# A change to a kernel

A Trainium2 kernel in raw Bass. Each change is traced through the code before it is run; then its result is given, and at the end why.

## The inputs

From the reference program:

~~~python
kernel_name = 'mk_perceiver_d1_seqx_r8_d5b9d4'
~~~

The reference program's inputs, by name, type and shape:

~~~text
x: float32 [16, 64, 256]
ctx_2048: float32 [16, 1601, 256]
L0_xattn_ln_w: float32 [256]
L0_xattn_ln_b: float32 [256]
L0_xattn_wq: float32 [2048, 256]
L0_xattn_wq_scale: float32 []
L0_xattn_q_in_scale: float32 [256]
L0_xattn_wqx: float32 [2048, 256]
L0_xattn_wqx_scale: float32 []
L0_xattn_qx_in_scale: float32 [256]
L0_xattn_wk: float32 [1024, 256]
L0_xattn_wk_scale: float32 []
L0_xattn_k_in_scale: float32 [256]
L0_xattn_wv: float32 [1024, 256]
L0_xattn_wv_scale: float32 []
L0_xattn_v_in_scale: float32 [256]
L0_xattn_w_kv_x: float32 [2048, 256]
L0_xattn_qln_w: float32 [128]
L0_xattn_qln_b: float32 [128]
L0_xattn_kln_w: float32 [128]
L0_xattn_kln_b: float32 [128]
L0_xattn_qxln_w: float32 [128]
L0_xattn_qxln_b: float32 [128]
L0_xattn_kxln_w: float32 [128]
L0_xattn_kxln_b: float32 [128]
L0_xattn_wproj: float32 [256, 4096]
L0_xattn_proj_w_scale: float32 []
L0_xattn_proj_in_scale: float32 []
L0_xattn_proj_smooth: float32 [4096]
L0_attn_attn_norm_w: float32 [256]
L0_attn_ffn_norm_w: float32 [256]
L0_attn_qkv_w: float32 [768, 256]
L0_attn_o_w: float32 [256, 256]
L0_attn_ffn_up_w: float32 [1024, 256]
L0_attn_ffn_down_w: float32 [256, 512]
L0_ffn_gate_w: float32 [704, 256]
L0_ffn_up_w: float32 [704, 256]
L0_ffn_down_w: float32 [256, 704]
L0_ffn_gate_s: float32 [704]
L0_ffn_up_s: float32 [704]
L0_ffn_down_s: float32 [256]
~~~

## The kernel

This version passes the check below. Parts that the changes do not touch are left out, as marked.

~~~python
from contextlib import ExitStack
import numpy as np
import concourse.bass as bass
from concourse import mybir
ALU = mybir.AluOpType
ACT = mybir.ActivationFunctionType
F32 = mybir.dt.float32
F16 = mybir.dt.float16
BF16 = mybir.dt.bfloat16
I32 = mybir.dt.int32
U16 = mybir.dt.uint16
X = mybir.AxisListType.X
P = 128
B, S, C = 16, 64, 256
KC = C // P
G, HPG, D = 8, 2, 128
NH = G * HPG
BT = P // S
TILES = B // BT
T = B * S
L = 1601
CH = -(-L // P)
LP = CH * P
EPS = 1e-5
FP8_MAX = 448.0
FP8_MIN_NORMAL = 2.0 ** -6
FP8_ROUND = 1.5 * 2.0 ** 20
# ... lines 28 to 30 left out
SOFTMAX_SCALE = float(D) ** -0.5
class Chain:
    def __init__(self, eng, sem, total, turn, base=0):
        self.eng, self.sem, self.total, self.turn, self.base, self.n = eng, sem, total, turn, base, 0
    def done(self, ins):
        ins.then_inc(self.sem, 1)
        self.n += 1
        self.eng.wait_ge(self.sem, self.turn * self.total + self.base + self.n)
    def end(self):
        assert self.n == self.total, self.n
# ... lines 41 to 47 left out
def products(pe, out, lhs, rhs, start, stop, parts=((0, 0), (0, 1), (1, 0))):
    for n, (i, j) in enumerate(parts):
        last = pe.matmul(out, lhs[i], rhs[j], start=start and n == 0, stop=stop and n == len(parts) - 1)
    return last
EXACT_LEFT = ((0, 0), (0, 1))
def project_queries_and_self_attend(nc, a, scr_q, scr_core):
    with ExitStack() as ctx:
        def sb(name, shape, dt=F32):
            return ctx.enter_context(nc.sbuf_tensor("a_" + name, shape, dt))
        def sem(name):
            used.append(ctx.enter_context(nc.semaphore("a_" + name)))
            return used[-1]
# ... lines 60 to 62 left out
        NHEADS = 40
# ... lines 64 to 70 left out
        yb = sb("yb", [P, 2048], BF16)
        eb = sb("eb", [P, 2048], U16)
        yf = sb("yf", [P, 2048])
        mg = sb("mg", [P, 2048])
        raw = sb("raw", [P, NHEADS, D])
# ... lines 76 to 80 left out
        kT = sb("kT", [P, 2, BT, G, S], F16)
# ... lines 82 to 84 left out
        pt = sb("pt", [P, 2, 2 * G, P], F16)
        catc = sb("catc", [P, NH, P], F16)
        ident = sb("ident", [P, P])
        vec = sb("vec", [P, KC, 6])
        hv = sb("hv", [P, 8])
# ... lines 90 to 97 left out
        rs = sb("rs", [P, NHEADS])
        negmr = sb("negmr", [P, NHEADS])
        mx = sb("mx", [P, 2 * G])
        pr = ctx.enter_context(nc.psum_tensor("a_pr", [P, 4, 512], F32))
        tr = ctx.enter_context(nc.psum_tensor("a_tr", [P, 4, 512], F32))
# ... lines 103 to 109 left out
        passed = sem("passed")
# ... lines 111 to 132 left out
        probs_ready = sem("probs_ready")
        pthi_ready = sem("pthi_ready")
        ptlo_ready = sem("ptlo_ready")
# ... lines 136 to 142 left out
        HU = 10
        def exists(t, u):
            return u[0] != "t" or not (isinstance(t, int) and t == TILES - 1)
# ... lines 146 to 210 left out
        ACT_ORDER = [("v", 0), ("v", 1), ("x", 0), ("x", 1), ("t", 0), ("t", 1), ("t", 2), ("t", 3), ("e", 0), ("e", 1),
                     ("p", 0), ("p", 1), ("p", 2), ("p", 3), ("t", 4), ("t", 5), ("e", 2), ("e", 3),
                     ("t", 6), ("t", 7), ("e", 4), ("e", 5), ("t", 8), ("t", 9), ("e", 6), ("e", 7), ("e", 8), ("e", 9)]
# ... lines 214 to 387 left out
        def _(pe):
# ... lines 389 to 406 left out
            def fill(t, u):
# ... lines 408 to 410 left out
                if kind == "t":
# ... lines 412 to 415 left out
                    for i in range(4):
                        last = pe.transpose(tr[:, bank, i * P:(i + 1) * P], raw[:, 4 * j + i, :], ident[:])
                elif kind == "s":
                    pe.wait_ge(parts_ready, (t + 1) * HU)
                    for i in range(8):
                        g, b = 4 * j + i // 2, i % 2
                        last = products(pe, tr[:, bank, i * S:(i + 1) * S],
                                        [qT[:, n, b, g * P:(g + 1) * P] for n in range(2)],
                                        [kT[:, n, b, g, :] for n in range(2)], True, True)
                elif kind == "p":
                    pe.wait_ge(probs_ready, t * 2 + j // 2 + 1)
                    for i in range(4):
                        last = pe.transpose(tr[:, bank, i * P:(i + 1) * P], pp[:, 4 * j + i, :], ident[:])
                else:
                    pe.wait_ge(vlo_ready, t * 2 + 2)
                    pe.wait_ge(ptlo_ready, t * 4 + j + 1)
                    for i in range(4):
                        g = 2 * j + i // 2
                        last = products(pe, tr[:, bank, i * P:(i + 1) * P],
# ... lines 435 to 583 left out
def cross_attend(nc, a, scr_q, scr_x, used):
    SPT = 8
# ... lines 586 to 594 stand in the diff
        def sem(name):
            return ctx.enter_context(nc.semaphore("x_" + name))
# ... lines 597 to 635 stand in the diff
        ready = sem("ready")
# ... lines 637 to 650 stand in the diff
        ss_ready = sem("ss_ready")
# ... lines 652 to 669 stand in the diff
        onT_filled = sem("onT_filled")
        onThi_ready = sem("onThi_ready")
# ... lines 672 to 675 left out
        cat_ready = sem("cat_ready")
        xstored = sem("xstored")
        def first(t):
# ... lines 679 to 720 stand in the diff
        def tp_bank(j, o):
            return (j * len(TP_STEP) + TP_STEP.index(o)) % TPB
        def wait_tp(pe, t, j, o):
            n = j * len(TP_STEP) + TP_STEP.index(o) - TPB
            while n >= 0 or not first(t):
# ... lines 726 to 748 stand in the diff
            for s in used:
                sp.sem_clear(s)
            def load_weights(n):
                sp.dma_start(wst[n], a["w_kv_xT"].rearrange("(k p) n -> k p n", p=P)[n % 2, :, (n // 2) * 1024:(n // 2 + 1) * 1024]
                             ).then_inc(wst_ready[n], 16)
            def load_rows(b, half):
                dst = stage[:, half, 0:(7 if half == 0 else 5) * C].rearrange("p (c n) -> p c n", n=C)
                src = a["ctx"][bass.ds(b, 1)].rearrange("o l n -> (o l) n")
                lo, hi = (0, 7) if half == 0 else (7, 12)
# ... lines 758 to 792 stand in the diff
                        load_q(t, 1)
                    if j == 2 and not first(t):
                        store(t - 1)
# ... lines 796 to 805 stand in the diff
            tile(TILES - 1)
            store(TILES - 1)
            sp.wait_ge(xstored, TILES * 16)
        @block.gpsimd
        def _(gp):
            gp.memset(ident[:], 0.0).then_inc(ident_ready, 1)
# ... lines 812 to 874 stand in the diff
            tile(TILES - 1)
        @block.scalar
        def _(act):
            def parts_of_weights(n):
                dst = (wk, wv)[n // 2]
# ... lines 880 to 882 left out
                    act.wait_ge(wst_ready[n], 16)
                act.activation(dst[:, 0, n % 2], wst[n], ACT.Copy, scale=WSCALE).then_inc(kraw_ready, 1)
# ... lines 885 to 944 stand in the diff
                        part(t, j, o)
            tile(0)
            with act.Fori(1, TILES - 1) as t:
                tile(t)
            tile(TILES - 1)
            for o in (("oa", -2), ("oa", -1)):
# ... lines 951 to 971 stand in the diff
                pe.wait_ge(kn_ready, JK * 2 + (1 if i < A_CH // 2 else 2))
                cs = chunks(i)
                for g in range(2):
                    for n, c in enumerate(cs):
                        w = g * len(cs) + n
                        ins = pe.transpose(tp[:, bank, w * P:(w + 1) * P], kn[:, 2 * c + g, :], ident[:])
                ins.then_inc(tr_filled, 1)
            def part(t, j, o):
                if not exists(t, j, o):
# ... lines 981 to 986 stand in the diff
                if kind == "m":
# ... lines 988 to 1015 stand in the diff
                        if not (first(t) and lg == 0):
# ... lines 1017 to 1027 stand in the diff
                elif kind == "oa":
                    pe.wait_ge(on_ready, J * 2 + o[1] + 1)
                    for k in range(KC):
                        ins = pe.transpose(tp[:, bank, k * P:(k + 1) * P], on[:, o[1] % 2, k * P:(k + 1) * P], ident[:])
                    ins.then_inc(onT_filled, 1)
                elif kind == "ob":
                    g = ((j * 2 + o[1]) % G)
                    pe.wait_ge(onT_ready, J * 2 + o[1] + 1)
                    if first(t) and j < 2:
                        pe.wait_ge(wk_ready, 4)
                    for k in range(KC):
                        ins = products(pe, tp[:, bank, 0:P], [wv[:, p, k, g * D:(g + 1) * D] for p in range(2)],
                                       [onT[:, p, k * P:(k + 1) * P] for p in range(2)], k == 0, k == KC - 1)
                    ins.then_inc(xo_filled, 1)
            for i in range(KU):
# ... lines 1043 to 1049 stand in the diff
                for j in range(SPT):
                    for o in ORDER:
# ... lines 1052 to 1056 left out
            for o in [("oa", -2), ("ob", -2)] + [("pv", -1, i) for i in range(4)] + [("oa", -1), ("ob", -1)]:
                part(TILES - 1, SPT, o)
        @block.vector
# ... lines 1060 to 1068 stand in the diff
                v.wait_ge(wst_ready[n], 16)
                if n < 2:
# ... lines 1071 to 1074 left out
                    v.tensor_tensor(w3, w3, wm[:].unsqueeze(2).to_broadcast([P, G, D]), ALU.subtract).then_inc(setup, 1)
                v.wait_ge(kraw_ready, n + 1)
                v.scalar_tensor_tensor(dst[:, 1, n % 2], wst[n], WSCALE, dst[:, 0, n % 2], ALU.mult, ALU.subtract
                                       ).then_inc(wk_ready, 1)
            SETUP_K = 4
            v.wait_ge(ready, 32)
# ... lines 1081 to 1086 stand in the diff
                v.tensor_reduce(ss[:, 4 * i:4 * i + n], sq[:, (jk * KU + i) % 2, 0:n * D].rearrange("p (n d) -> p n d", d=D),
                                X, ALU.add).then_inc(ss_ready, 1)
            K_OPS = 1 + RSQRT_OPS
            def root(JK, n):
                if n == 0:
                    v.wait_ge(ss_ready, (JK + 1) * KU)
# ... lines 1093 to 1104 left out
            def normalise(JK, half):
                if half == 0:
                    v.wait_ge(k_chain, SETUP_K + (JK + 1) * K_OPS)
                    if not (isinstance(JK, int) and JK < 1):
                        v.wait_ge(tr_filled, JK * KU)
                lo, hi = (0, 2 * A_CH) if half == 0 else (2 * A_CH, 2 * CH)
# ... lines 1111 to 1116 stand in the diff
                J = t * SPT + j
                kind = o[0]
                if kind == "norm":
# ... lines 1120 to 1147 stand in the diff
                    v.wait_ge(onThi_ready, J * 2 + o[1] + 1)
                    v.tensor_tensor(onT[:, 1], tp[:, tp_bank(j, o), 0:C], onT[:, 0], ALU.subtract).then_inc(onT_ready, 1)
                elif kind == "ob":
                    g = (j * 2 + o[1]) % G
                    v.wait_ge(xo_filled, J * 2 + o[1] + 1)
# ... lines 1153 to 1158 left out
            def quantise(t, J, j, n):
                slot = (j // SPB + 1) % 2
                if n == 0:
                    v.wait_ge(y_ready, (J - 1) * 2)
                else:
                    v.wait_ge(q_chain, 2 + (t * BT + j // SPB - 1) * QUANT + n)
# ... lines 1165 to 1173 stand in the diff
                    if not slot:
                        v.wait_ge(xstored, 16 * t)
                    v.tensor_tensor(catx[:].rearrange("p h (b s) -> p b h s", b=BT)[:, slot],
                                    y[:, slot].rearrange("p (h s) -> p h s", s=S), yf[:].rearrange("p (h s) -> p h s", s=S),
                                    ALU.subtract).then_inc(cat_ready, 1)
                    return
# ... lines 1180 to 1185 stand in the diff
                if JK == 0:
                    normalise(0, 0)
                    normalise(0, 1)
            def tile(t):
                for j in range(SPT):
                    for o in DVE_ORDER:
                        part(t, j, o)
            tile(0)
# ... lines 1194 to 1200 stand in the diff
def finish(nc, a, scr_core, scr_x, out):
    HD = C // NH
    NB = 8
    BL = S // NB
# ... lines 1205 to 1209 left out
    with ExitStack() as ctx:
        def sb(name, shape, dt=F32):
            return ctx.enter_context(nc.sbuf_tensor("f_" + name, shape, dt))
        def sem(name):
            return ctx.enter_context(nc.semaphore("f_" + name))
# ... lines 1215 to 1229 left out
        ident = sb("ident", [P, P])
# ... lines 1231 to 1239 left out
        pj = sb("pj", [P, 2, C])
# ... lines 1241 to 1253 left out
        sc = sb("sc", [P, 2, BL, NH])
# ... lines 1255 to 1260 left out
        ps = ctx.enter_context(nc.psum_tensor("f_ps", [P, 2, 4, 512], F32))
        vec_ready = sem("vec_ready")
        tw_ready = sem("tw_ready")
        passed = sem("passed")
# ... lines 1265 to 1283 left out
        ctx_ready, ctxT_filled, ctxT_ready, o_done = lanes("ctx_ready"), lanes("ctxT_filled"), lanes("ctxT_ready"), lanes("o_done")
# ... lines 1285 to 1299 left out
        def _(sp):
# ... lines 1301 to 1321 left out
            def store(it, lane):
                sp.wait_ge(out_ready[lane], it + 1)
                sp.dma_start(out.rearrange("(t p) c -> t p c", p=P)[bass.ds(it * 2 + lane, 1)].rearrange("o p c -> (o p) c"),
                             hf[:, lane, 0:C]).then_inc(stored[lane], 16)
# ... lines 1326 to 1732 left out
    scr_x = nc.dram_tensor("scr_x", (TILES, P, NH * P), F16, kind="Internal").ap()
# ... lines 1734 to 1792 left out
~~~

## The check

Each version is built for the chip and then run in the instruction-level simulator with its race detector on. The run must end, and the outputs must be finite and agree with the reference within bounds. A version can fail by a data race, a semaphore race, a deadlock, NaN or inf, wrong values, a read of memory that it has not written, or a refusal by the build. The simulator fills memory that was never written with NaN and refuses most reads of bytes that still belong to an earlier tile.

## Change 1, to the kernel above

~~~diff
--- before.py
+++ after.py
@@ -586,9 +586,8 @@
     SPB = SPT // BT
     STEPS = SPB * B
     KU = 7
-    REM = L - 1536
     A_CH = 4
-    TPB = 3
+    TPB = 2
     with ExitStack() as ctx:
         def sb(name, shape, dt=F32):
             return ctx.enter_context(nc.sbuf_tensor("x_" + name, shape, dt))
@@ -597,39 +596,40 @@
         wk = sb("wk", [P, 2, KC, G * D], F16)
         wv = sb("wv", [P, 2, KC, G * D], F16)
         stage = sb("stage", [P, 2, 7 * C])
-        ctxT = sb("ctxT", [P, 2, 2, KC, LP], F16)
+        ctxT = sb("ctxT", [P, 2, 2, CH * KC, P], F16)
         ctxp = sb("ctxp", [P, 2, 2, CH, C], F16)
         kraw = sb("kraw", [P, 2 * CH, D])
         kn = sb("kn", [P, 2 * CH, D])
         wst = [kraw[:, 8 * n:8 * n + 8].rearrange("p n d -> p (n d)") for n in range(3)] + [
             kn[:, 0:8].rearrange("p n d -> p (n d)")]
         sq = sb("sq", [P, 2, 512])
-        kf = sb("kf", [P, 4, 512])
         kT = sb("kT", [P, 2, 2, 2, LP], F16)
-        pb = sb("pb", [P, 2, LP])
-        pt = sb("pt", [P, 2, 2, LP], F16)
+        pb = sb("pb", [P, 2, L])
+        ph = sb("ph", [P, 2, 2, LP], F16)
+        pt = sb("pt", [P, 2, 2, CH, P], F16)
         qs = sb("qs", [P, BT, 2, NH * S], F16)
         on = sb("on", [P, 2, C])
         onT = sb("onT", [P, 2, C], F16)
         y = sb("y", [P, 2, NH * S])
         yb = sb("yb", [P, NH * S], BF16)
-        eb = sb("eb", [P, NH * S], U16)
+        eb = [y[:, slot].bitcast(U16)[:, 0:NH * S] for slot in range(2)]
         yf = sb("yf", [P, NH * S])
         catx = sb("catx", [P, NH, P], F16)
         ident = sb("ident", [P, P])
         hv = sb("hv", [P, 8])
+        kb = sb("kb", [P, 2], F16)
+        qb = sb("qb", [P, 2, G])
         smooth = sb("smooth", [P, 2 * NH])
         wm = sb("wm", [P, G])
         ss = sb("ss", [P, 2 * CH])
         rk = sb("rk", [P, 2 * CH])
         tk = sb("tk", [P, 2 * CH])
-        srem = sb("srem", [P, 2, REM])
         m1 = sb("m1", [P, 2])
         m2 = sb("m2", [P, 2])
         negm = sb("negm", [P, 2])
         ls = sb("ls", [P, 2, 2])
         rl = sb("rl", [P, 2])
-        s3 = ctx.enter_context(nc.psum_tensor("x_s3", [P, 1536], F32))
+        s4 = ctx.enter_context(nc.psum_tensor("x_s4", [P, 2048], F32))
         ox = ctx.enter_context(nc.psum_tensor("x_ox", [P, 512], F32))
         kc = ctx.enter_context(nc.psum_tensor("x_kc", [P, 512], F32))
         tp = ctx.enter_context(nc.psum_tensor("x_tp", [P, TPB, 512], F32))
@@ -637,14 +637,16 @@
         wst_ready = [sem(f"wst_ready{n}") for n in range(4)]
         setup = sem("setup")
         wk_ready = sem("wk_ready")
+        kb_ready = sem("kb_ready")
         pads_ready = sem("pads_ready")
         passed = sem("passed")
+        passed_sp = sem("passed_sp")
         ident_ready = sem("ident_ready")
         q_ready = [sem("q_ready0"), sem("q_ready1")]
         stage_ready = [sem("stage_ready0"), sem("stage_ready1")]
         ctx_hi = sem("ctx_hi")
         ctx_ready = sem("ctx_ready")
-        ctxT_ready = sem("ctxT_ready")
+        ctxT_ready = [sem("ctxT_ready0"), sem("ctxT_ready1")]
         kc_filled = sem("kc_filled")
         kraw_ready = sem("kraw_ready")
         sq_ready = sem("sq_ready")
@@ -652,18 +654,17 @@
         k_chain = sem("k_chain")
         kn_ready = sem("kn_ready")
         tr_filled = sem("tr_filled")
-        kf_ready = sem("kf_ready")
         khi_ready = sem("khi_ready")
         kT_ready = sem("kT_ready")
-        sr_filled = sem("sr_filled")
-        sr_ready = sem("sr_ready")
+        qb_filled = sem("qb_filled")
+        qb_ready = sem("qb_ready")
         sc_done = sem("sc_done")
         m_chain = sem("m_chain")
         negm_ready = sem("negm_ready")
         probs_ready = sem("probs_ready")
-        pt_filled = sem("pt_filled")
-        pthi_ready = sem("pthi_ready")
-        ptlo_ready = sem("ptlo_ready")
+        phi_ready = sem("phi_ready")
+        plo_ready = sem("plo_ready")
+        pt_ready = [sem("pt_ready0"), sem("pt_ready1")]
         pv_done = sem("pv_done")
         o_chain = sem("o_chain")
         on_ready = sem("on_ready")
@@ -679,42 +680,40 @@
             return isinstance(t, int) and t == 0
         def last(t):
             return isinstance(t, int) and t == TILES - 1
-        ORDER = [("m", 0), ("sr", 0), ("sc", 0), ("pv", -1, 0), ("pv", -1, 1), ("tr", 0), ("oa", -2), ("m", 1),
-                 ("tr", 1), ("ob", -2), ("pt", 0, 0), ("pv", -1, 2), ("pt", 0, 1), ("m", 2), ("tr", 2), ("pt", 0, 2),
-                 ("pv", -1, 3), ("pt", 0, 3), ("m", 3), ("tr", 3), ("sr", 1), ("sc", 1), ("m", 4), ("pv", 0, 0),
-                 ("tr", 4), ("oa", -1), ("pv", 0, 1), ("m", 5), ("tr", 5), ("ob", -1), ("tr", 6), ("pv", 0, 2),
-                 ("pt", 1, 0), ("m", 6), ("pt", 1, 1), ("pt", 1, 2), ("pv", 0, 3), ("pt", 1, 3)]
-        ACT_ORDER = [("sr", 0), ("m", 0), ("tr", 0), ("oa", -2), ("exp", 0), ("m", 1), ("tr", 1), ("pt", 0, 0),
-                     ("pt", 0, 1), ("m", 2), ("tr", 2), ("pt", 0, 2), ("pt", 0, 3), ("m", 3), ("tr", 3), ("sr", 1),
-                     ("m", 4), ("tr", 4), ("oa", -1), ("exp", 1), ("m", 5), ("tr", 5), ("tr", 6), ("pt", 1, 0),
-                     ("m", 6), ("pt", 1, 1), ("pt", 1, 2), ("pt", 1, 3)]
-        DVE_ORDER = [("norm", 0), ("max", 0), ("oa", -2), ("norm", 1), ("m", 0), ("m", 1), ("ob", -2), ("quant", 0),
-                     ("pt", 0, 0), ("pt", 0, 1), ("quant", 1), ("m", 2), ("pt", 0, 2), ("on", -1), ("pt", 0, 3),
-                     ("quant", 2), ("m", 3), ("max", 1), ("quant", 3), ("m", 4), ("oa", -1), ("m", 5), ("quant", 4),
-                     ("ob", -1), ("pt", 1, 0), ("m", 6), ("rs", 0), ("rs", 1), ("rs", 2), ("pt", 1, 1), ("rs", 3),
-                     ("rs", 4), ("pt", 1, 2), ("rs", 5), ("rs", 6), ("on", 0), ("rs", 7), ("rs", 8), ("pt", 1, 3),
-                     ("rs", 9), ("rs", 10)]
-        TP_KINDS = ("sr", "tr", "pt", "oa", "ob")
+        ORDER = [("qb",), ("sc", 0), ("m", 0), ("oa", -2), ("pv", -1, 0), ("tr", 0), ("ob", -2), ("m", 1),
+                 ("pv", -1, 1), ("tr", 1), ("sc", 1), ("m", 2), ("pv", -1, 2), ("pv", -1, 3), ("tr", 2), ("m", 3),
+                 ("tr", 3), ("m", 4), ("oa", -1), ("tr", 4), ("m", 5), ("ob", -1), ("tr", 5), ("m", 6), ("tr", 6),
+                 ("pv", 0, 0), ("pv", 0, 1), ("pv", 0, 2), ("pv", 0, 3)]
+        ACT_ORDER = [("qb",), ("raw", 0), ("oa", -2), ("exp", 0), ("tr", 0), ("raw", 1), ("phi", 0), ("sq", 0),
+                     ("tr", 1), ("sq", 1), ("raw", 2), ("exp", 1), ("sq", 2), ("tr", 2), ("raw", 3), ("phi", 1),
+                     ("tr", 3), ("sq", 3), ("raw", 4), ("oa", -1), ("tr", 4), ("sq", 4), ("raw", 5), ("tr", 5),
+                     ("sq", 5), ("raw", 6), ("tr", 6), ("sq", 6)]
+        DVE_ORDER = [("on", -2), ("norm", 0), ("max", 0), ("oa", -2), ("norm", 1), ("tr", 0), ("ob", -2), ("ss", 0),
+                     ("quant", 0), ("tr", 1), ("ss", 1), ("max", 1), ("quant", 1), ("ss", 2), ("on", -1), ("tr", 2),
+                     ("quant", 2), ("tr", 3), ("ss", 3), ("oa", -1), ("tr", 4), ("ss", 4), ("quant", 3), ("ob", -1),
+                     ("tr", 5), ("ss", 5), ("quant", 4), ("tr", 6), ("ss", 6)] + [("rs", n) for n in range(11)]
+        TP_KINDS = ("qb", "tr", "oa", "ob")
         TP_STEP = [o for o in ORDER if o[0] in TP_KINDS]
         def exists(t, j, o):
             kind = o[0]
+            before = kind in ("pv", "on", "oa", "ob") and o[1] < 0
             if j >= SPT:
-                return kind in ("pv", "on", "oa", "ob") and o[1] < 0
-            if kind in ("m", "rs"):
+                return before
+            if kind == "qb":
+                return j % SPB == 0
+            if kind in ("m", "raw", "sq", "ss", "rs"):
                 return not last(t) or j + 2 < SPT
             if kind in ("tr", "norm"):
                 return not last(t) or j + 1 < SPT
-            if kind in ("pv", "on", "oa", "ob") and o[1] < 0 or kind == "quant":
-                return j % SPB == 1 and not (first(t) and j < SPB) if kind == "quant" else not (first(t) and j == 0)
-            return True
-        def read(t, j, o):
+            if kind == "quant":
+                return j % SPB == 1 and not (first(t) and j < SPB)
+            return not before or not (first(t) and j == 0)
+        def freed(t, j, o):
             J = t * SPT + j
+            if o[0] == "qb":
+                return qb_ready, t * BT + j // SPB + 1
             if o[0] == "tr":
-                return kf_ready, (J + 1) * KU + o[1] + 1
-            if o[0] == "pt":
-                return ptlo_ready, (J * 2 + o[1]) * 4 + o[2] + 1
-            if o[0] == "sr":
-                return sr_ready, J * 2 + o[1] + 1
+                return kT_ready, (J + 1) * KU + o[1] + 1
             if o[0] == "oa":
                 return onT_ready, J * 2 + o[1] + 1
             return y_ready, J * 2 + o[1] + 1
@@ -726,23 +725,20 @@
                 pt_, pj, po = (t, n // len(TP_STEP), TP_STEP[n % len(TP_STEP)]) if n >= 0 else \
                     (t - 1, SPT + n // len(TP_STEP), TP_STEP[n % len(TP_STEP)])
                 if exists(pt_, pj, po):
-                    s, value = read(pt_, pj, po)
+                    s, value = freed(pt_, pj, po)
                     pe.wait_ge(s, value)
                     return
                 n -= TPB
-            pe.wait_ge(kf_ready, KU)
+            pe.wait_ge(kT_ready, KU)
         def chunks(i):
             return range(2 * i, min(2 * i + 2, CH))
-        def pieces(rows, half, slot):
-            if rows:
-                for lo, hi in ([(0, 2), (2, 4), (4, 6), (6, 7)] if half == 0 else [(7, 9), (9, 11), (11, 12), (12, 13)]):
-                    n = L - 12 * P if hi == CH else P
-                    yield (stage[0:n, half, (lo - 7 * half) * C:(hi - 7 * half) * C],
-                           [ctxp[0:n, slot, p, lo:hi, :].rearrange("p c n -> p (c n)") for p in range(2)])
-            else:
-                for i in range(4):
-                    lo, hi = L * i // 4, L * (i + 1) // 4
-                    yield stage[:, half, lo:hi], [ctxT[:, slot, p, half, lo:hi] for p in range(2)]
+        def halves(half):
+            return (0, 7) if half == 0 else (7, CH)
+        def pieces(half, slot):
+            for lo, hi in ([(0, 2), (2, 4), (4, 6), (6, 7)] if half == 0 else [(7, 9), (9, 11), (11, 12), (12, 13)]):
+                n = L - 12 * P if hi == CH else P
+                yield (stage[0:n, half, (lo - 7 * half) * C:(hi - 7 * half) * C],
+                       [ctxp[0:n, slot, p, lo:hi, :].rearrange("p c n -> p (c n)") for p in range(2)])
         block = ctx.enter_context(nc.Block("x_blk"))
         @block.sync
         def _(sp):
@@ -758,35 +754,53 @@
                 sp.dma_start(dst, src[lo * P:hi * P, :].rearrange("(c p) n -> p c n", p=P)).then_inc(stage_ready[half], 16)
                 if half:
                     sp.dma_start(stage[0:L - 12 * P, 1, 5 * C:6 * C], src[12 * P:L, :]).then_inc(stage_ready[half], 16)
-            def load_features(b, half):
-                src = a["ctxT"][bass.ds(b, 1)].rearrange("o c l -> (o c) l")
-                sp.dma_start(stage[:, half, 0:L], src[half * P:(half + 1) * P, :]).then_inc(stage_ready[half], 16)
+            def turn_rows(b, slot, half):
+                sp.wait_ge(ctx_ready, b * 8 + 4 * half + 4)
+                sp.sem_inc(passed_sp, 1)
+                lo, hi = halves(half)
+                for p in range(2):
+                    sp.dma_start_transpose(ctxT[:, slot, p, lo * KC:hi * KC, :],
+                                           ctxp[:, slot, p, lo:hi, :].rearrange("p c n -> p (c n)")
+                                           ).then_inc(ctxT_ready[half], 16)
             def load_q(t, b):
                 src = scr_q[bass.ds(t, 1)].rearrange("o p (i b n) -> (o p) i b n", i=2, b=BT)[:, :, b, :]
                 sp.dma_start(qs[:, b], src).then_inc(q_ready[b], 16)
-            for half in range(2):
-                load_weights(half)
-                load_features(0, half)
+            def turn_probs(J, A_):
+                for p, made in enumerate((phi_ready, plo_ready)):
+                    sp.wait_ge(made, J * 2 + A_ + 1)
+                    sp.sem_inc(passed_sp, 1)
+                    if p == 0 and not (isinstance(J, int) and J == 0):
+                        sp.wait_ge(pv_done, J * 2 + A_ - 1)
+                        sp.sem_inc(passed_sp, 1)
+                    sp.dma_start_transpose(pt[:, A_, p], ph[:, A_, p]).then_inc(pt_ready[A_], 16)
+            def store(t):
+                sp.wait_ge(cat_ready, (t + 1) * BT)
+                sp.dma_start(scr_x[bass.ds(t, 1)].rearrange("o p n -> (o p) n"), catx[:].rearrange("p h n -> p (h n)")
+                             ).then_inc(xstored, 16)
+            load_rows(0, 0)
+            load_weights(0)
+            load_weights(1)
+            load_rows(0, 1)
             sp.dma_start(hv[:], a["head_vec"]).then_inc(ready, 16)
             sp.dma_start(smooth[:], a["smooth"]).then_inc(ready, 16)
             load_weights(2)
             load_weights(3)
             load_q(0, 0)
             for half in range(2):
-                sp.wait_ge(ctxT_ready, 4 * half + 4)
-                load_rows(0, half)
-            for half in range(2):
-                sp.wait_ge(ctx_ready, 4 * half + 4)
-                load_features(1, half)
+                turn_rows(0, 0, half)
+                load_rows(1, half)
             def tile(t):
                 for j in range(SPT):
+                    J = t * SPT + j
                     jj, b = j % SPB, t * BT + j // SPB
+                    turn_probs(J, 0)
                     if jj < 2 and not (last(t) and j >= SPB):
-                        sp.wait_ge(ctxT_ready, (b + 1) * 8 + 4 * jj + 4)
-                        load_rows(b + 1, jj)
-                    if jj >= 2 and not last(t):
-                        sp.wait_ge(ctx_ready, (b + 1) * 8 + 4 * (jj - 2) + 4)
-                        load_features(b + 2, jj - 2)
+                        if not (first(t) and j < SPB):
+                            sp.wait_ge(kc_filled, b * SPB * KU)
+                            sp.sem_inc(passed_sp, 1)
+                        turn_rows(b + 1, (j // SPB + 1) % 2, jj)
+                        if not last(t):
+                            load_rows(b + 2, jj)
                     if j == 1:
                         if not first(t):
                             sp.wait_ge(sc_done, t * 16)
@@ -796,10 +810,7 @@
                     if j == 5 and not last(t):
                         sp.wait_ge(sc_done, t * 16 + 8)
                         load_q(t + 1, 0)
-            def store(t):
-                sp.wait_ge(cat_ready, (t + 1) * BT)
-                sp.dma_start(scr_x[bass.ds(t, 1)].rearrange("o p n -> (o p) n"), catx[:].rearrange("p h n -> p (h n)")
-                             ).then_inc(xstored, 16)
+                    turn_probs(J, 1)
             tile(0)
             with sp.Fori(1, TILES - 1) as t:
                 tile(t)
@@ -812,63 +823,40 @@
             gp.wait_ge(ident_ready, 1)
             gp.affine_select(out=ident[:], in_=ident[:], compare_op=ALU.not_equal, fill=1.0, base=0,
                              pattern=[[-1, P]], channel_multiplier=1).then_inc(ident_ready, 1)
-            gp.wait_ge(pads_ready, 10)
-            def met():
+            gp.wait_ge(pads_ready, 8)
+            def convert_piece(half, slot, b, n):
+                src, (hi, lo) = list(pieces(half, slot))[n]
+                if n == 0:
+                    gp.wait_ge(stage_ready[half], (32 if half else 16) * (b + 1))
                 gp.sem_inc(passed, 1)
-            def convert(rows, half, b, slot, loads, n):
-                src, (hi, lo) = list(pieces(rows, half, slot))[n]
-                if n == 0:
-                    gp.wait_ge(stage_ready[half], 16 * loads)
-                met()
                 gp.tensor_scalar(hi, src, 1.0, 0.0, ALU.mult, ALU.add).then_inc(ctx_hi, 1)
-                return hi, lo, src
-            def convert_piece(rows, half, b, slot, loads, n, hi_count):
-                hi, lo, src = convert(rows, half, b, slot, loads, n)
-                gp.wait_ge(ctx_hi, hi_count)
-                gp.tensor_tensor(lo, src, hi, ALU.subtract).then_inc(ctx_ready if rows else ctxT_ready, 1)
-            hi = 0
-            for rows, b in ((False, 0), (True, 0), (False, 1)):
-                for half in range(2):
-                    for n in range(4):
-                        hi += 1
-                        loads = (2 + half) if rows else (1 if b == 0 else 3 + half)
-                        convert_piece(rows, half, b, b % 2, loads, n, hi)
-            def split_unit(JK, j, i):
-                cs = chunks(i)
-                n = len(cs) * P
-                gp.wait_ge(kf_ready, JK * KU + i + 1)
-                if i == 0 and not (isinstance(JK, int) and JK < 2):
-                    gp.wait_ge(sc_done, (JK - 1) * 2)
-                met()
-                src = kf[:, (j * KU + i) % 4, 0:2 * n].rearrange("p (g n) -> p g n", g=2)
-                dst = [kT[:, j % 2, p, :, cs[0] * P:cs[0] * P + n] for p in range(2)]
-                gp.tensor_scalar(dst[0], src, 1.0, 0.0, ALU.mult, ALU.add).then_inc(khi_ready, 1)
-                gp.wait_ge(khi_ready, JK * KU + i + 1)
-                gp.tensor_tensor(dst[1], src, dst[0], ALU.subtract).then_inc(kT_ready, 1)
-            for i in range(KU):
-                split_unit(0, 0, i)
+                gp.wait_ge(ctx_hi, b * 8 + half * 4 + n + 1)
+                gp.tensor_tensor(lo, src, hi, ALU.subtract).then_inc(ctx_ready, 1)
+            for half in range(2):
+                for n in range(4):
+                    convert_piece(half, 0, 0, n)
+            def low_probs(J, A_):
+                gp.wait_ge(phi_ready, J * 2 + A_ + 1)
+                if not (isinstance(J, int) and J == 0):
+                    gp.wait_ge(pt_ready[A_], J * 32)
+                gp.sem_inc(passed, 1)
+                gp.tensor_tensor(ph[:, A_, 1, 0:L], pb[:, A_], ph[:, A_, 0, 0:L], ALU.subtract).then_inc(plo_ready, 1)
             def tile(t):
                 for j in range(SPT):
-                    JK = t * SPT + j + 1
+                    J = t * SPT + j
                     jj, b = j % SPB, t * BT + j // SPB
-                    rows = jj < 2
-                    convert_here = (rows and not (last(t) and j >= SPB)) or (not rows and not last(t))
-                    half = jj % 2
-                    slot = (j // SPB + 1) % 2 if rows else (j // SPB) % 2
-                    for i in range(KU):
-                        if exists(t, j, ("tr", i)):
-                            split_unit(JK, j + 1, i)
-                        if i >= 2 and i < 6 and convert_here:
-                            n = i - 2
-                            if n == 0 and not (first(t) and j < 2):
-                                if rows:
-                                    gp.wait_ge(pv_done, b * 8)
-                            if n == 0 and not rows:
-                                gp.wait_ge(kc_filled, (b + 1) * SPB * KU)
-                            per_b = 3 if half else 2
-                            loads = (4 if half else 3) + b * per_b + ((2 if half else 1) if rows else per_b)
-                            hi_count = 24 + b * 16 + jj * 4 + n + 1
-                            convert_piece(rows, half, b, slot, loads, n, hi_count)
+                    slot = (j // SPB + 1) % 2
+                    convert_here = jj < 2 and not (last(t) and j >= SPB)
+                    low_probs(J, 0)
+                    if convert_here:
+                        if jj == 0 and not (first(t) and j < SPB):
+                            gp.wait_ge(pv_done, b * 8)
+                        for n in range(2):
+                            convert_piece(jj, slot, b + 1, n)
+                    low_probs(J, 1)
+                    if convert_here:
+                        for n in range(2, 4):
+                            convert_piece(jj, slot, b + 1, n)
             tile(0)
             with gp.Fori(1, TILES - 1) as t:
                 tile(t)
@@ -885,60 +873,72 @@
             for n in range(4):
                 parts_of_weights(n)
             act.wait_ge(ready, 32)
-            def raw(t, JK, jk, i):
+            act.activation(kb[:, 0:1], hv[:, 7:8], ACT.Copy).then_inc(kb_ready, 1)
+            act.wait_ge(wk_ready, 4)
+            def raw(JK, i):
                 u = JK * KU + i
                 n = len(chunks(i)) * 2 * P
                 act.wait_ge(kc_filled, u + 1)
                 if not (isinstance(JK, int) and JK < 1):
                     act.wait_ge(kn_ready, (JK - 1) * 2 + (1 if i < A_CH // 2 else 2))
-                src = kc[:, 0:n]
-                act.activation(kraw[:, 4 * i:4 * i + n // P, :].rearrange("p n d -> p (n d)"), src, ACT.Copy
+                act.activation(kraw[:, 4 * i:4 * i + n // P, :].rearrange("p n d -> p (n d)"), kc[:, 0:n], ACT.Copy
                                ).then_inc(kraw_ready, 1)
+            def square(JK, jk, i):
+                u = JK * KU + i
+                n = len(chunks(i)) * 2 * P
+                act.wait_ge(kraw_ready, 4 + u + 1)
                 if not (isinstance(JK, int) and u < 2):
                     act.wait_ge(ss_ready, u - 1)
-                act.activation(sq[:, (jk * KU + i) % 2, 0:n], src, ACT.Square).then_inc(sq_ready, 1)
-            def keep_k(JK, jk, i, bank):
+                act.activation(sq[:, (jk * KU + i) % 2, 0:n], kraw[:, 4 * i:4 * i + n // P, :].rearrange("p n d -> p (n d)"),
+                               ACT.Square).then_inc(sq_ready, 1)
+            def high_k(JK, jk, i, bank):
                 u = JK * KU + i
-                n = len(chunks(i)) * 2 * P
+                cs = chunks(i)
+                n = len(cs) * P
                 act.wait_ge(tr_filled, u + 1)
-                if not (isinstance(JK, int) and u < 4):
-                    act.wait_ge(kT_ready, u - 3)
-                act.activation(kf[:, (jk * KU + i) % 4, 0:n], tp[:, bank, 0:n], ACT.Identity, scale=hv[:, 3:4],
-                               bias=hv[:, 7:8]).then_inc(kf_ready, 1)
+                if i == 0 and not (isinstance(JK, int) and JK < 2):
+                    act.wait_ge(sc_done, (JK - 1) * 2)
+                act.activation(kT[:, jk % 2, 0, :, cs[0] * P:cs[0] * P + n],
+                               tp[:, bank, 0:2 * n].rearrange("p (g n) -> p g n", g=2), ACT.Copy, scale=hv[:, 3:4]
+                               ).then_inc(khi_ready, 1)
             def part(t, j, o):
                 if not exists(t, j, o):
                     return
                 J = t * SPT + j
                 kind = o[0]
-                if kind == "m":
-                    raw(t, J + 2, j + 2, o[1])
+                if kind == "raw":
+                    raw(J + 2, o[1])
+                elif kind == "sq":
+                    square(J + 2, j + 2, o[1])
                 elif kind == "tr":
-                    keep_k(J + 1, j + 1, o[1], tp_bank(j, o))
-                elif kind == "sr":
-                    act.wait_ge(sr_filled, J * 2 + o[1] + 1)
-                    act.activation(srem[:, o[1]], tp[:, tp_bank(j, o), 0:REM], ACT.Copy).then_inc(sr_ready, 1)
+                    high_k(J + 1, j + 1, o[1], tp_bank(j, o))
+                elif kind == "qb":
+                    act.wait_ge(qb_filled, t * BT + j // SPB + 1)
+                    act.activation(qb[:, 0], tp[:, tp_bank(j, o), 0:G], ACT.Copy)
+                    act.activation(qb[:, 1], tp[:, tp_bank(j, o), 0:G], ACT.Copy, scale=SOFTMAX_SCALE).then_inc(qb_ready, 1)
                 elif kind == "exp":
                     A_ = o[1]
-                    act.wait_ge(sr_ready, J * 2 + A_ + 1)
                     act.wait_ge(negm_ready, J * 2 + A_ + 1)
-                    act.activation(pb[:, A_, 0:1536], s3[:], ACT.Exp, bias=negm[:, A_:A_ + 1], scale=SOFTMAX_SCALE,
-                                   accum_out=ls[:, A_, 0:1])
-                    act.activation(pb[:, A_, 1536:L], srem[:, A_], ACT.Exp, bias=negm[:, A_:A_ + 1], scale=SOFTMAX_SCALE,
-                                   accum_out=ls[:, A_, 1:2]).then_inc(probs_ready, 1)
-                elif kind == "pt":
-                    A_, i = o[1], o[2]
-                    n = min(4, CH - 4 * i) * P
-                    act.wait_ge(pt_filled, (J * 2 + A_) * 4 + i + 1)
-                    act.activation(pt[:, A_, 0, i * 512:i * 512 + n], tp[:, tp_bank(j, o), 0:n], ACT.Copy
-                                   ).then_inc(pthi_ready, 1)
+                    if not (first(t) and j == 0):
+                        act.wait_ge(plo_ready, J * 2 + A_ - 1)
+                    act.activation(pb[:, A_], s4[:, 0:L], ACT.Exp, bias=negm[:, A_:A_ + 1], scale=SOFTMAX_SCALE,
+                                   accum_out=ls[:, j % 2, A_:A_ + 1]).then_inc(probs_ready, 1)
+                elif kind == "phi":
+                    A_ = o[1]
+                    act.wait_ge(probs_ready, J * 2 + A_ + 1)
+                    if not (first(t) and j == 0):
+                        act.wait_ge(pt_ready[A_], J * 32)
+                    act.activation(ph[:, A_, 0, 0:L], pb[:, A_], ACT.Copy).then_inc(phi_ready, 1)
                 elif kind == "oa":
                     act.wait_ge(onT_filled, J * 2 + o[1] + 1)
                     act.activation(onT[:, 0], tp[:, tp_bank(j, o), 0:C], ACT.Copy).then_inc(onThi_ready, 1)
             for i in range(KU):
-                raw(0, 0, 0, i)
+                raw(0, i)
+                square(0, 0, i)
             for i in range(KU):
-                keep_k(0, 0, i, i % TPB)
-                raw(0, 1, 1, i)
+                high_k(0, 0, i, i % TPB)
+                raw(1, i)
+                square(1, 1, i)
             def tile(t):
                 for j in range(SPT):
                     for o in ACT_ORDER:
@@ -951,21 +951,20 @@
                 part(TILES - 1, SPT, o)
         @block.tensor
         def _(pe):
-            pe.wait_ge(pads_ready, 10)
+            pe.wait_ge(pads_ready, 8)
             pe.wait_ge(ident_ready, 2)
             pe.wait_ge(wk_ready, 2)
             def project_k(JK, jk, i):
                 u = JK * KU + i
-                if i == 0 and jk % SPB == 0:
-                    pe.wait_ge(ctxT_ready, 8 * (JK // SPB + 1) if isinstance(JK, int) else JK * 2 + 8)
-                if not (isinstance(JK, int) and u < 1):
-                    pe.wait_ge(sq_ready, u)
+                if jk % SPB == 0 and i in (0, 3):
+                    pe.wait_ge(ctxT_ready[i // 3], 32 * (JK // SPB + 1) if isinstance(JK, int) else JK * 8 + 32)
+                pe.wait_ge(kraw_ready, 4 + u)
                 gp_ = jk % SPB
                 slot = (jk // SPB) % 2
                 for n, c in enumerate(chunks(i)):
                     for k in range(KC):
                         ins = products(pe, kc[:, n * 256:(n + 1) * 256],
-                                       [ctxT[:, slot, p, k, c * P:(c + 1) * P] for p in range(2)],
+                                       [ctxT[:, slot, p, c * KC + k, :] for p in range(2)],
                                        [wk[:, p, k, gp_ * 256:(gp_ + 1) * 256] for p in range(2)], k == 0, k == KC - 1)
                 ins.then_inc(kc_filled, 1)
             def transpose_k(JK, i, bank):
@@ -981,6 +980,7 @@
                     return
                 J = t * SPT + j
                 kind = o[0]
+                b = j // SPB
                 if kind in TP_KINDS:
                     bank = tp_bank(j, o)
                     wait_tp(pe, t, j, o)
@@ -988,28 +988,26 @@
                     project_k(J + 2, j + 2, o[1])
                 elif kind == "tr":
                     transpose_k(J + 1, o[1], bank)
-                elif kind in ("sr", "sc"):
+                elif kind == "qb":
+                    pe.wait_ge(q_ready[b], 16 * (t + 1))
+                    if first(t) and j == 0:
+                        pe.wait_ge(kb_ready, 2)
+                    for g in range(G):
+                        ins = products(pe, tp[:, bank, g:g + 1], [qs[:, b, p, g * P:(g + 1) * P] for p in range(2)],
+                                       [kb[:, p:p + 1] for p in range(2)], True, True)
+                    ins.then_inc(qb_filled, 1)
+                elif kind == "sc":
                     A_ = o[1]
-                    b, g = (j // SPB), (j % SPB) * 2 + A_
-                    if kind == "sr" and A_ == 0:
+                    g = (j % SPB) * 2 + A_
+                    if A_ == 0:
                         pe.wait_ge(kT_ready, (J + 1) * KU)
-                        if j % SPB == 0:
-                            pe.wait_ge(q_ready[b], 16 * (t + 1))
-                    if kind == "sc" and not (first(t) and j * 2 + A_ == 0):
+                    if not (first(t) and j * 2 + A_ == 0):
                         pe.wait_ge(probs_ready, J * 2 + A_)
-                    for n in (range(3) if kind == "sc" else (3,)):
-                        w = 512 if n < 3 else REM
-                        out = s3[:, n * 512:n * 512 + w] if n < 3 else tp[:, bank, 0:REM]
-                        ins = products(pe, out, [qs[:, b, p, g * P:(g + 1) * P] for p in range(2)],
+                    for n in range(4):
+                        w = min(512, L - 512 * n)
+                        ins = products(pe, s4[:, n * 512:n * 512 + w], [qs[:, b, p, g * P:(g + 1) * P] for p in range(2)],
                                        [kT[:, j % 2, p, A_, n * 512:n * 512 + w] for p in range(2)], True, True)
-                    ins.then_inc(sc_done if kind == "sc" else sr_filled, 1)
-                elif kind == "pt":
-                    A_, i = o[1], o[2]
-                    pe.wait_ge(probs_ready, J * 2 + A_ + 1)
-                    for n in range(min(4, CH - 4 * i)):
-                        c = 4 * i + n
-                        ins = pe.transpose(tp[:, bank, n * P:(n + 1) * P], pb[:, A_, c * P:(c + 1) * P], ident[:])
-                    ins.then_inc(pt_filled, 1)
+                    ins.then_inc(sc_done, 1)
                 elif kind == "pv":
                     A_, i, group, lg = o[1] % 2, o[2], J * 2 + o[1], j * 2 + o[1]
                     if i == 0:
@@ -1017,11 +1015,11 @@
                             pe.wait_ge(on_ready, group)
                         if lg % G == 0:
                             pe.wait_ge(ctx_ready, t * SPT * 2 + lg + 8)
-                    pe.wait_ge(ptlo_ready, group * 4 + i + 1)
+                        pe.wait_ge(pt_ready[A_], 16 * (group - A_) + 32)
                     slot = (lg // G) % 2
                     for n in range(min(4, CH - 4 * i)):
                         c = 4 * i + n
-                        ins = products(pe, ox[:, 0:C], [pt[:, A_, p, c * P:(c + 1) * P] for p in range(2)],
+                        ins = products(pe, ox[:, 0:C], [pt[:, A_, p, c, :] for p in range(2)],
                                        [ctxp[:, slot, p, c, :] for p in range(2)], c == 0, c == CH - 1)
                     if i == 3:
                         ins.then_inc(pv_done, 1)
@@ -1043,7 +1041,7 @@
                 project_k(0, 0, i)
             for i in range(KU):
                 if i >= TPB:
-                    pe.wait_ge(kf_ready, i - TPB + 1)
+                    pe.wait_ge(kT_ready, i - TPB + 1)
                 transpose_k(0, i, i % TPB)
                 project_k(1, 1, i)
             def tile(t):
@@ -1060,9 +1058,8 @@
         def _(v):
             for slot in range(2):
                 for p in range(2):
-                    v.memset(ctxT[:, slot, p, :, L:LP], 0.0).then_inc(pads_ready, 1)
                     v.memset(ctxp[64:P, slot, p, CH - 1, :], 0.0).then_inc(pads_ready, 1)
-                v.memset(pb[:, slot, L:LP], 0.0).then_inc(pads_ready, 1)
+                    v.memset(ph[:, slot, p, L:LP], 0.0).then_inc(pads_ready, 1)
             QUANT = 4
             for n in range(4):
                 dst = (wk, wv)[n // 2]
@@ -1081,6 +1078,8 @@
             c = Chain(v, q_chain, 2, 0)
             c.done(v.reciprocal(smooth[:], smooth[:]))
             c.done(v.tensor_scalar(smooth[:], smooth[:], 1.0 / WSCALE, None, ALU.mult))
+            v.wait_ge(kb_ready, 1)
+            v.tensor_tensor(kb[:, 1:2], hv[:, 7:8], kb[:, 0:1], ALU.subtract).then_inc(kb_ready, 1)
             def square_sum(JK, jk, i):
                 n = len(chunks(i)) * 2
                 v.wait_ge(sq_ready, JK * KU + i + 1)
@@ -1111,6 +1110,13 @@
                 v.wait_ge(kraw_ready, 4 + JK * KU + (A_CH // 2 if half == 0 else KU))
                 v.tensor_tensor(kn[:, lo:hi, :], kraw[:, lo:hi, :], rk[:, lo:hi].unsqueeze(2).to_broadcast([P, hi - lo, D]),
                                 ALU.mult).then_inc(kn_ready, 1)
+            def low_k(JK, jk, i, bank):
+                cs = chunks(i)
+                n = len(cs) * P
+                v.wait_ge(khi_ready, JK * KU + i + 1)
+                hi, lo = (kT[:, jk % 2, p, :, cs[0] * P:cs[0] * P + n] for p in range(2))
+                v.scalar_tensor_tensor(lo, tp[:, bank, 0:2 * n].rearrange("p (g n) -> p g n", g=2), hv[:, 3:4], hi,
+                                       ALU.mult, ALU.subtract).then_inc(kT_ready, 1)
             def part(t, j, o):
                 if not exists(t, j, o):
                     return
@@ -1120,28 +1126,26 @@
                     normalise(J + 1, o[1])
                 elif kind == "rs":
                     root(J + 2, o[1])
-                elif kind == "m":
+                elif kind == "ss":
                     square_sum(J + 2, j + 2, o[1])
+                elif kind == "tr":
+                    low_k(J + 1, j + 1, o[1], tp_bank(j, o))
                 elif kind == "max":
                     A_ = o[1]
+                    g = (j % SPB) * 2 + A_
                     v.wait_ge(sc_done, J * 2 + A_ + 1)
-                    v.tensor_reduce(m1[:, A_:A_ + 1], s3[:], X, ALU.max).then_inc(m_chain, 1)
-                    v.wait_ge(sr_ready, J * 2 + A_ + 1)
-                    v.tensor_reduce(m2[:, A_:A_ + 1], srem[:, A_], X, ALU.max).then_inc(m_chain, 1)
-                    v.wait_ge(m_chain, (J * 2 + A_ + 1) * 2)
-                    v.tensor_scalar(negm[:, A_:A_ + 1], m1[:, A_:A_ + 1], m2[:, A_:A_ + 1], -SOFTMAX_SCALE, ALU.max,
-                                    ALU.mult).then_inc(negm_ready, 1)
-                elif kind == "pt":
-                    A_, i = o[1], o[2]
-                    n = min(4, CH - 4 * i) * P
-                    v.wait_ge(pthi_ready, (J * 2 + A_) * 4 + i + 1)
-                    v.tensor_tensor(pt[:, A_, 1, i * 512:i * 512 + n], tp[:, tp_bank(j, o), 0:n],
-                                    pt[:, A_, 0, i * 512:i * 512 + n], ALU.subtract).then_inc(ptlo_ready, 1)
+                    v.tensor_reduce(m1[:, A_:A_ + 1], s4[:, 0:L], X, ALU.max).then_inc(m_chain, 1)
+                    v.wait_ge(qb_ready, t * BT + j // SPB + 1)
+                    v.wait_ge(m_chain, J * 4 + A_ * 2 + 1)
+                    v.tensor_tensor(m2[:, A_:A_ + 1], m1[:, A_:A_ + 1], qb[:, 0, g:g + 1], ALU.add).then_inc(m_chain, 1)
+                    v.wait_ge(m_chain, J * 4 + A_ * 2 + 2)
+                    v.scalar_tensor_tensor(negm[:, A_:A_ + 1], m2[:, A_:A_ + 1], -SOFTMAX_SCALE, qb[:, 1, g:g + 1],
+                                           ALU.mult, ALU.add).then_inc(negm_ready, 1)
                 elif kind == "on":
                     A_ = o[1] % 2
-                    c = Chain(v, o_chain, 2, J * 2 + o[1])
-                    c.done(v.tensor_tensor(rl[:, A_:A_ + 1], ls[:, A_, 0:1], ls[:, A_, 1:2], ALU.add))
-                    c.done(v.reciprocal(rl[:, A_:A_ + 1], rl[:, A_:A_ + 1]))
+                    v.wait_ge(probs_ready, J * 2 + o[1] + 1)
+                    c = Chain(v, o_chain, 1, J * 2 + o[1])
+                    c.done(v.reciprocal(rl[:, A_:A_ + 1], ls[:, (j + 1) % 2, A_:A_ + 1]))
                     v.wait_ge(pv_done, J * 2 + o[1] + 1)
                     v.tensor_scalar(on[:, A_], ox[:, 0:C], rl[:, A_:A_ + 1], None, ALU.mult).then_inc(on_ready, 1)
                 elif kind == "oa":
@@ -1165,9 +1169,9 @@
                 if n == 0:
                     ins = v.tensor_scalar(yb[:], y[:, slot], FP8_MAX, -FP8_MAX, ALU.min, ALU.max)
                 elif n == 1:
-                    ins = v.tensor_scalar(eb[:], yb[:].bitcast(U16), 0x7F80, None, ALU.bitwise_and)
+                    ins = v.tensor_scalar(eb[slot], yb[:].bitcast(U16), 0x7F80, None, ALU.bitwise_and)
                 elif n == 2:
-                    ins = v.tensor_scalar(yf[:], eb[:].bitcast(BF16), FP8_MIN_NORMAL, FP8_ROUND, ALU.max, ALU.mult)
+                    ins = v.tensor_scalar(yf[:], eb[slot].bitcast(BF16), FP8_MIN_NORMAL, FP8_ROUND, ALU.max, ALU.mult)
                 elif n == 3:
                     ins = v.tensor_tensor(y[:, slot], yf[:], yb[:], ALU.add)
                 else:
@@ -1180,6 +1184,8 @@
                 ins.then_inc(q_chain, 1)
             for JK in range(2):
                 for i in range(KU):
+                    if JK == 1:
+                        low_k(0, 0, i, i % TPB)
                     square_sum(JK, JK, i)
                 for n in range(K_OPS):
                     root(JK, n)
@@ -1194,7 +1200,7 @@
             with v.Fori(1, TILES - 1) as t:
                 tile(t)
             tile(TILES - 1)
-            for o in (("oa", -2), ("ob", -2), ("on", -1), ("oa", -1), ("ob", -1)):
+            for o in (("on", -2), ("oa", -2), ("ob", -2), ("on", -1), ("oa", -1), ("ob", -1)):
                 part(TILES - 1, SPT, o)
             for n in range(5):
                 quantise(TILES - 1, STEPS + 1, SPT + 1, n)
~~~

### Trace

1. Hunks in order.
 - Constants: `TPB` 3→2, `REM` removed.
 - SBUF: `ctxT` reshaped to blocks, `kf`, `srem` and `eb` removed, `pb` cut to L, `ph`, `kb`, `qb` added, `pt` blocked, `eb` aliased onto `y`. PSUM: `s3`→`s4`.
 - Semaphores: `kb_ready`, `passed_sp`, `qb_*`, `phi_ready`, `plo_ready`, paired `ctxT_ready` and `pt_ready`.
 - Order tables, `exists`, `freed`, `pieces`.
 - SP: DMA transposes for `ctxT` and `pt`.
 - GpSimd: only ctx conversion and low probabilities.
 - ScalarE: `raw`, `square`, `high_k`, `qb`, `exp`, `phi`.
 - TensorE: `qb`, a four-piece `sc`, no `pt` transposes.
 - VectorE: `low_k`, new `max`, `on` with -2, `eb[slot]`, changed epilogue.

2. Space. PSUM: s4 4 + ox 1 + kc 1 + tp 2 = 8 banks, exactly full. SBUF bytes per partition:
 - wk+wv 16384, stage 14336, ctxT 26624, ctxp 26624, kraw+kn 26624, sq 4096, kT 26624: 141312.
 - pb 12808, ph 13312, pt 13312, qs 8192: 188936.
 - on 2048, onT 1024, y 8192, yb 2048, yf 4096, catx 4096, ident 512: 210952.
 - Small tensors 620: 211572.

 Rounding each tensor to 32 bytes adds about 240. The Trainium skill's SBUF page gives 224−16 = 208 KiB = 212992. It fits by over 1 KB.

3. `ctxT` transpose. The source for half 0 is [128, 7·256], two-byte. The destination is blocks 0..13, block c·2+k. `project_k` reads `ctxT[:, slot, p, c * KC + k, :]`, which is channel half k of chunk c, as required. Half 1 is blocks 14..25. Units i=0..2 touch chunks 0..5; i=3 touches 6 and 7 and waits for `ctxT_ready[1]`. Both counts are 32 per batch; JK=4b gives JK·8+32 = 32(b+1). The wait closes it. All transposes issue from SP, so the two-stream corruption named in the skill's DMA page does not arise within this phase.
 The same page asks for 32-byte SBUF alignment. `pb` is 12808 bytes, 8 mod 32, and `ph` follows it. Whether the allocator rounds is not printed for this call; this stays a small risk.

4. `ctxT` overwrite. Batch b+1 uses the slot of b−1. SP waits `kc_filled` at b·28, meaning JK<4b. For b=1 that is 28, batch 0 projected. In the first four steps slot 1 is fresh. Could batch b+1 increments satisfy the wait for batch b? SP first needs `phi_ready` of J=4b, which follows scores that TensorE issues after that wait. Closed.

5. `stage` and `ctxp`. `load_rows(b + 2, jj)` follows `sp.wait_ge(ctx_ready, b * 8 + 4 * half + 4)`, posted by the low part, the last reader of stage. Load counts are 16(b+1) and 32(b+1), matching one and two DMAs. Largest index: t=6, b=13, loads 15. GpSimd rewrites a `ctxp` slot after `pv_done` b·8; the transpose that read it completed before TensorE projected from it, hence before that count. Pads: 2·2·2 = 8 memsets, and all three `pads_ready` values are 8 where printed.

6. Probabilities. `exp` (J,A) waits `plo_ready` 2J+A−1, the low part of (J−1,A). `phi` and `low_probs` wait `pt_ready[A]` at 32J, so both earlier transposes have finished reading `ph`. The transpose writes `pt` after `pv_done` 2J+A−1, group 2(J−1)+A. `pv` waits 16(group−A)+32: for o=−1 at J=1, group 1, A=1, this is 32. Columns L..LP of both `ph` halves are memset and never rewritten. Their visibility to SP runs through TensorE's `pads_ready` wait, `sc_done`, `negm_ready` and `phi_ready`. GpSimd touches only SBUF.

7. K path. `high_k` reads the tp bank and posts `khi_ready`; `low_k` waits for it, so the two engines never meet in the bank. The bank is released by `kT_ready` (J+1)·7+i+1. kT slot reuse waits `sc_done` (JK−1)·2, both scores of JK−2. `kc` is released by `kraw_ready` 4+u, all raws before u plus four weights. `act.wait_ge(wk_ready, 4)` keeps the first raw off the staged weights.

8. tp banks. TP_STEP has 12 entries: qb0, oa1, tr0:0, ob1, tr1:0, tr2:1, tr3:0, oa1, tr4:0, ob1, tr5:0, tr6:1. Twelve is even, so a bank does not drift by step. Where qb is missing, the search steps back by 2 to tr5 of the previous step. First use falls to `kT_ready` 7. In the epilogue, `oa` −2 gives n=95 (tr6, absent at j=7), then 93 (`ob` −1, present). Closed.

9. Bias removal. q·bias is constant along each row. `negm` = −S(m1+qb)+S·qb = −S·m1, so the unbiased scores are shifted by their own maximum and softmax is unchanged. `kb`: ScalarE posts 1, VectorE waits for it and posts 2, TensorE waits 2. `qb` rewrite at j=4 follows `exp` 1 of j=3, which waited for the last `negm` that read it. `m_chain` runs 4J+2A+1 and +2: for J=0, 1, 2, then 3, 4.

10. `on` and `ls`. `exp` writes `ls[:, j % 2, A]`; `on` at j+1 reads `(j + 1 + 1) % 2`, the same parity. Rewrite at j+2 needs a `negm` that VectorE issues after both reads; each reciprocal is also waited on by Chain, total 1. `pv` waits `on_ready` group, so `ox` has been read. The VectorE epilogue has `on` −2 for group 126, and −1 for 127.

11. `eb` on `y`. Stage 0 copies y to yb, stage 1 writes eb into the first half of the y slot, stage 2 reads it, stage 3 rewrites y; `q_chain` waits separate them. At j=5 the slot is 0 while `ob` −2 is group 8, slot 1. No clash.

12. Deadlock. Suspicion: SP holds `turn_probs(J, 1)` behind `turn_rows`, which needs pieces 2 and 3, which GpSimd does after `low_probs(J, 1)`. That needs `phi` 1, which needs `exp` 1, sc1 and only `pt_ready[1]` of J−1. No loop through SP's later work. TensorE tr2 waits `ob` −2, early in DVE_ORDER; DVE `on` −1 needs `pv(-1,3)`, which precedes tr2. ScalarE raw3 needs m3, which needs raw2 and tr2. sq2 follows `exp` 1, and `ss` 2 follows `max` 1. `m` 0 at jj=2 needs the jj=0 turn, already issued. TensorE's last `pv` waits `pt_ready[0]` of J, whose transposes need `phi` 0 and the low part of J and, of `pv`, only earlier ones. Prologue: transpose i≥2 waits `kT_ready` i−1, and `low_k` alternates with `square_sum`. No cycle.

13. Operands. `low_k` has one PSUM tensor and SBUF hi, start partitions all 0. Each score piece is ≤512 columns within a bank; the last is 65. `exp` reads 1601 columns, all written. Each `qb` column is finished before the next start flag clears bits. All legal.

14. No fault survives. The riskiest new access is the `pt` transpose overwrite, closed by `sp.wait_ge(pv_done, J * 2 + A_ - 1)`. The remaining doubts are alignment of `ph` and the tight SBUF total. The forecast is a pass.

Verdict before the run: it passes the check (chance of passing: 77 in 100).

### Result

The version passed the check. It also gave the right result on a Trainium2 chip.

## Why change 1 passed

A near version failed with a data race:

~~~text
RaceCondition: Single-core race (core 0)
WRITE(x_ls) without proper synchronization with prior op READ(x_ls) which is DVE instruction #3698, but this WRITE is only synchronized with DVE instructions through #3697.
Prior Instruction I-15823 : DVE Reciprocal wait:S[x_probs_ready]>=124 out=[dt.float32@x_rl_set+1:[[2, 128], [1, 1]]] in=[dt.float32@x_ls_set+1:[[2, 128], [1, 1]]]  update:S[x_o_chain]++1
[cut]
~~~

From that version to this one:

~~~diff
--- before.py
+++ after.py
@@ -628,5 +628,5 @@
         m2 = sb("m2", [P, 2])
         negm = sb("negm", [P, 2])
-        ls = sb("ls", [P, 2])
+        ls = sb("ls", [P, 2, 2])
         rl = sb("rl", [P, 2])
         s4 = ctx.enter_context(nc.psum_tensor("x_s4", [P, 2048], F32))
@@ -923,5 +923,5 @@
                         act.wait_ge(plo_ready, J * 2 + A_ - 1)
                     act.activation(pb[:, A_], s4[:, 0:L], ACT.Exp, bias=negm[:, A_:A_ + 1], scale=SOFTMAX_SCALE,
-                                   accum_out=ls[:, A_:A_ + 1]).then_inc(probs_ready, 1)
+                                   accum_out=ls[:, j % 2, A_:A_ + 1]).then_inc(probs_ready, 1)
                 elif kind == "phi":
                     A_ = o[1]
@@ -1146,5 +1146,5 @@
                     v.wait_ge(probs_ready, J * 2 + o[1] + 1)
                     c = Chain(v, o_chain, 1, J * 2 + o[1])
-                    c.done(v.reciprocal(rl[:, A_:A_ + 1], ls[:, A_:A_ + 1]))
+                    c.done(v.reciprocal(rl[:, A_:A_ + 1], ls[:, (j + 1) % 2, A_:A_ + 1]))
                     v.wait_ge(pv_done, J * 2 + o[1] + 1)
                     v.tensor_scalar(on[:, A_], ox[:, 0:C], rl[:, A_:A_ + 1], None, ALU.mult).then_inc(on_ready, 1)
~~~

The place most easily broken is the row sum `ls`. In `DVE_ORDER`, `("max", 1)` stands before `("on", -1)`. So `exp` 1 of step J, released by `negm_ready` from that `max`, may write its sum before VectorE has read the sum of step J−1. The kept lines are `accum_out=ls[:, j % 2, A_:A_ + 1]` and `ls[:, (j + 1) % 2, A_:A_ + 1]`: write and pending read use different slots. The same slot is written again at J+2, whose `max` 1 comes after the `on` of J+1, and `Chain` has waited for that reciprocal.

The near version had `ls` as `[P, 2]`. Its message names the reciprocal waiting for `x_probs_ready` >= 124 on `x_ls_set+1`: J·2−1+1 = 124, so J = 62, A = 1, t = 7, j = 6. There `quant` and `ss` do not exist, so the `negm` instruction directly precedes the reciprocal. That matches the write being synchronised through #3697 but not #3698. The message names the write only as `WRITE(x_ls)`, and its instruction is cut; by the code, the write that this `negm` releases is `exp` 1 of J = 62. The deciding rule, that a write must be ordered after the earlier read, comes from the message; the order comes from the code.

The trace in hindsight. Step 10 decided it: the parity match is the protection the near version lacked. The near version already had the `Chain` wait; with two slots, that wait and a rewrite at j+2 behind a `negm` issued after the reads are enough. It did not spell out that `max` 1 precedes `on` −1, which is why one slot would fail. Step 14 named the `pt` overwrite as riskiest; that was closed too, but the near run points to `ls`. The pass on the simulator and the right result on a chip settle the doubts left open in steps 2 and 3, the SBUF total and the alignment of `ph`. Step 5 covered `pads_ready` only as far as printed; its "all three" overcounts if it means waits, since only two are printed, GpSimd's and TensorE's, both for 8.

To carry over. When an engine order lets the next step's producer be released before the previous step's reader of a small accumulator, check that the accumulator has a slot per step in flight, and that reuse of a slot waits, directly or through other engines, on the read itself, on a later compute instruction of the reading engine or on an explicit drain of it.
